# A change to a kernel

A Trainium2 kernel in Tile for eight cores. Each change is traced through the code before it is run; then its result is given, and at the end why.

## The inputs

From the reference program:

~~~python
kernel_name = 'mk_adaln_d1_jaxref_r8_333ef6'
~~~

The reference program's inputs, by name, type and shape, before any split over the cores:

~~~text
L0_attn_x: bfloat16 [16, 256, 128]
L0_attn_A_log: bfloat16 [64]
L0_attn_WB: bfloat16 [64, 128]
L0_attn_bB: bfloat16 [64]
L0_attn_WC: bfloat16 [64, 128]
L0_attn_bC: bfloat16 [64]
L0_attn_Wd: bfloat16 [1, 128]
L0_attn_bd: bfloat16 [1]
L0_attn_Wo: bfloat16 [128, 64]
L0_attn_bo: bfloat16 [128]
L0_ffn_centroids: bfloat16 [64, 128]
L0_ffn_expert_biases: bfloat16 [64]
L0_ffn_Ws_up: bfloat16 [128, 64]
L0_ffn_Ws_down: bfloat16 [64, 128]
L0_ffn_W_up: bfloat16 [64, 128, 64]
L0_ffn_W_down: bfloat16 [64, 64, 128]
L0_c: bfloat16 [16, 128]
L0_wmod: bfloat16 [128, 768]
~~~

## The kernel

This version passes the check below.

~~~python
import concourse.bass as bass
import concourse.tile as tile
from concourse import mybir
from concourse.masks import make_identity
from concourse.libnrt import PhysicalAddress, get_dma_mask_from_physical, logical_to_physical_core_id
F32 = mybir.dt.float32
BF16 = mybir.dt.bfloat16
ACT = mybir.ActivationFunctionType
ALU = mybir.AluOpType
AX = mybir.AxisListType
EPS_LN = 1e-5
EPS = 1e-6
def input_shard_spec():
    ax = ("core_a", "core_b", "hbm")
    return {"L0_attn_x": (ax, None, None), "L0_c": (ax, None)}
def kernel(tc, ins, outs):
    nc = tc.nc
    V, S, G, T = nc.vector, nc.scalar, nc.gpsimd, nc.tensor
    x = ins["L0_attn_x"]
    out = outs[0]
    ET = mybir.EngineType
    with (
        tc.tile_pool(name="w", bufs=1) as wp,
        tc.tile_pool(name="a", bufs=1) as ap,
        tc.tile_pool(name="dram", bufs=1, space=bass.MemoryType.DRAM) as dp,
        tc.tile_pool(name="pu", bufs=2, space=bass.MemoryType.PSUM) as pu,
        tc.tile_pool(name="px", bufs=1, space=bass.MemoryType.PSUM) as px,
        tc.tile_pool(name="pm", bufs=2, space=bass.MemoryType.PSUM) as pm,
        nc.allow_non_contiguous_dma("small weights"),
        tc.manual_schedule(engines={ET.PE, ET.Activation, ET.DVE, ET.Pool, ET.SP}),
    ):
        def sb(shape, dt, name):
            return wp.tile(shape, dt, name=name)
        def col(name):
            return ins[name].rearrange("(n o) -> n o", o=1)
        x_sb = sb([128, 2, 2, 128], BF16, "x_sb")
        xv = x.rearrange("b (c p j) d -> b p c (j d)", c=2, j=2)
        cT = sb([128, 2], BF16, "cT")
        wmod = sb([128, 768], BF16, "wmod")
        wstk = sb([128, 128], BF16, "wstk")
        wo = sb([128, 64], BF16, "wo")
        eb1 = sb([1, 64], BF16, "eb1")
        wsu = sb([128, 64], BF16, "wsu")
        wsd = sb([64, 128], BF16, "wsd")
        wup = sb([128, 64, 64], BF16, "wup")
        wdn = sb([128, 32, 128], BF16, "wdn")
        wdn_src = ins["L0_ffn_W_down"].rearrange("(q a) f d -> (a f) q d", a=2)
        wup_src = ins["L0_ffn_W_up"].rearrange("e d f -> d e f")
        cWd, cbd, cA, cbB, cbo = (sb([128, 1], BF16, n) for n in ("cWd", "cbd", "cA", "cbB", "cbo"))
        def twice(t):
            return t.rearrange("(b p) ... -> b p ...", b=2)
        for b in range(2):
            (nc.sync if b == 0 else nc.gpsimd).dma_start(out=x_sb[b * 64:(b + 1) * 64].rearrange("p c j d -> p c (j d)"), in_=xv[b])
        nc.scalar.dma_start(out=cT[:], in_=ins["L0_c"].rearrange("b d -> d b"))
        nc.scalar.dma_start(out=wmod[:], in_=ins["L0_wmod"][:, :])
        nc.sync.dma_start(out=wstk[0:64, :], in_=ins["L0_attn_WB"][:, :])
        nc.sync.dma_start(out=wstk[64:128, :], in_=ins["L0_ffn_centroids"][:, :])
        nc.sync.dma_start(out=cWd[:], in_=ins["L0_attn_Wd"].rearrange("o n -> n o"))
        nc.sync.dma_start(out=cbd[:], in_=ins["L0_attn_bd"].rearrange("(o n) -> o n", o=1).to_broadcast([128, 1]))
        for a in range(2):
            nc.sync.dma_start(out=cA[a * 64:(a + 1) * 64, :], in_=col("L0_attn_A_log"))
        nc.sync.dma_start(out=wo[:], in_=ins["L0_attn_Wo"][:, :])
        for a in range(2):
            nc.sync.dma_start(out=cbB[a * 64:(a + 1) * 64, :], in_=col("L0_attn_bB"))
        nc.sync.dma_start(out=cbo[:], in_=col("L0_attn_bo"))
        nc.sync.dma_start(out=eb1[:], in_=ins["L0_ffn_expert_biases"].rearrange("(o n) -> o n", o=1))
        nc.sync.dma_start(out=wsu[:], in_=ins["L0_ffn_Ws_up"][:, :])
        nc.sync.dma_start(out=wsd[:], in_=ins["L0_ffn_Ws_down"][:, :])
        for i in range(4):
            nc.sync.dma_start(out=wup[:, i * 16:(i + 1) * 16, :], in_=wup_src[:, i * 16:(i + 1) * 16, :])
        for i in range(2):
            nc.sync.dma_start(out=wdn[:, i * 16:(i + 1) * 16, :], in_=wdn_src[:, i * 16:(i + 1) * 16, :])
        S.preload_act_table_set("silu_and_others")
        idf = sb([128, 128], F32, "idf")
        make_identity(nc, idf[:])
        junk = sb([128, 512], BF16, "junk")
        V.memset(junk[:], 0.0)
        lneps = sb([128, 1], F32, "lneps")
        V.memset(lneps[:], -13.815510557964274)
        tiny = sb([128, 1], F32, "tiny")
        V.memset(tiny[:], 1e-12)
        mhalf = sb([128, 2], F32, "mhalf")
        V.memset(mhalf[:], -0.5)
        ones64 = sb([64, 64], BF16, "ones64")
        V.memset(ones64[:], 1.0)
        ones1 = sb([1, 128], BF16, "ones1")
        V.memset(ones1[:], 1.0)
        cum = ap.tile([128, 257], F32, name="cum")
        V.memset(cum[:, 0:1], 0.0)
        idb = sb([128, 128], BF16, "idb")
        V.tensor_copy(out=idb[:], in_=idf[:])
        warm_ps = px.tile([128, 512], F32, name="warm_ps", tag="y0")
        def warm(n, cols=512, t=None):
            t = warm_ps if t is None else t
            for _ in range(n):
                T.matmul(t[:, 0:cols], lhsT=junk[:, 0:128], rhs=junk[:, 0:cols], start=True, stop=True)
        warm(9)
        st1 = sb([128, 2, 2, 6], F32, "st1")
        mv1 = sb([128, 2, 2, 2], F32, "mv1")
        r1 = sb([128, 2, 2], F32, "r1")
        def stats(src, st, mv, r, c):
            for j in range(2):
                V.bn_stats(out=st[:, c, j, :], in_=src(j))
            for j in range(2):
                V.bn_aggr(out=mv[:, c, j, :], in_=st[:, c, j, :])
            V.tensor_scalar(out=r[:, c, :], in0=mv[:, c, :, 1], scalar1=EPS_LN, scalar2=None, op0=ALU.add)
            G.tensor_tensor(out=r[:, c, :], in0=r[:, c, :], in1=mhalf[:], op=ALU.pow)
        sc = sb([128, 2], F32, "sc")
        hl = sb([128, 4], BF16, "hl")
        S.activation(sc[:], cT[:], ACT.Silu)
        S.activation(hl[:, 0:2], cT[:], ACT.Silu)
        S.preload_act_table_set("softplus")
        G.tensor_tensor(out=hl[:, 2:4], in0=sc[:], in1=hl[:, 0:2], op=ALU.subtract)
        h1 = [[sb([128, 128], F32, f"h1{c}{j}") for j in range(2)] for c in range(2)]
        h1T = [[sb([128, 64, 2], F32, f"h1T{c}{b}") for b in range(2)] for c in range(2)]
        mod = sb([128, 6, 2], F32, "mod")
        ca1 = sb([128, 2], F32, "ca1")
        mb = [pu.tile([128, 2, 512], F32, name=f"mb{b}", tag="up") for b in range(2)]
        h1T_ps = [[mb[b][:, 0, 0:128].rearrange("p (j t) -> p j t", j=2) for b in range(2)], None]
        wt_ps = px.tile([128, 128], BF16, name="wt_ps", tag="y1")
        mod_ps = pm.tile([128, 6, 2], F32, name="mod_ps", tag="m")
        wbT = sb([128, 64], F32, "wbT")
        cen2 = sb([128, 2, 64], F32, "cen2")
        wdr = sb([128, 64], F32, "wdr")
        def norm1(c):
            for j in range(2):
                V.tensor_scalar(out=h1[c][j][:], in0=x_sb[:, c, j, :], scalar1=mv1[:, c, j, 0:1], scalar2=r1[:, c, j:j + 1],
                                op0=ALU.subtract, op1=ALU.mult)
        def tr1(c):
            if c == 1:
                t = [pm.tile([128, 2, 64], F32, name=f"h1p{b}", tag="m") for b in range(2)]
                h1T_ps[1] = [t[0][:], t[1][:]]
            for b in range(2):
                for j in range(2):
                    T.transpose(h1T_ps[c][b][:, j], h1[c][j][b * 64:(b + 1) * 64, :], idf[b * 64:(b + 1) * 64, b * 64:(b + 1) * 64])
        def evac1(c, b):
            if (c, b) == (1, 0):
                V.tensor_scalar(out=h1T[c][b][:].rearrange("p t j -> p j t"), in0=h1T_ps[c][b],
                                scalar1=ca1[:, b:b + 1], scalar2=mod[:, 0, b:b + 1], op0=ALU.mult, op1=ALU.add)
            else:
                S.activation(h1T[c][b][:].rearrange("p t j -> p j t"), h1T_ps[c][b], ACT.Identity,
                             bias=mod[:, 0, b:b + 1], scale=ca1[:, b:b + 1])
        for c in range(2):
            stats(lambda j: x_sb[:, c, j, :], st1, mv1, r1, c)
        T.transpose(wt_ps[:], wstk[:], idb[:])
        S.copy(out=wbT[:], in_=wt_ps[:, 0:64])
        for i in (1, 0, 2, 3, 4, 5):
            for k in range(2):
                T.matmul(mod_ps[:, i, :], lhsT=wmod[:, i * 128:(i + 1) * 128], rhs=hl[:, 2 * k:2 * k + 2], start=(k == 0), stop=(k == 1))
        S.activation(ca1[:], mod_ps[:, 1, :], ACT.Identity, bias=1.0)
        S.copy(out=mod[:], in_=mod_ps[:])
        norm1(0)
        G.tensor_copy(out=wdr[:], in_=cWd[:].to_broadcast([128, 64]))
        colf = sb([128, 3], F32, "colf")
        G.tensor_copy(out=colf[:, 0:1], in_=cbd[:])
        tr1(0)
        warm(2, 256)
        norm1(1)
        for b in range(2):
            evac1(0, b)
        Ap = sb([128, 1], F32, "Ap")
        S.activation(Ap[:], cA[:], ACT.Softplus)
        tr1(1)
        warm(1, 256)
        for b in range(2):
            evac1(1, b)
        for i in range(2):
            V.tensor_copy(out=cen2[:, i, :], in_=wt_ps[:, 64:128])
        db = pu.tile([128, 2, 512], F32, name="db", tag="up")
        db1 = pu.tile([128, 2, 512], F32, name="db1", tag="up")
        dl_ps, bt_ps = [db[:, 0, 0:128], db1[:, 0, 0:128]], [db[:, 1, 0:128], db1[:, 1, 0:128]]
        dlt = ap.tile([128, 256], F32, name="dlt")
        cs = [slice(c * 128, (c + 1) * 128) for c in range(2)]
        def proj(dst, w, c):
            for b in range(2):
                T.matmul(dst[c][b * 64:(b + 1) * 64, :], lhsT=w[:], rhs=h1T[c][b][:].rearrange("p t j -> p (t j)"),
                         start=True, stop=True)
        proj(dl_ps, wdr, 0)
        warm(1, 256)
        S.activation(dlt[:, cs[0]], dl_ps[0], ACT.Softplus, bias=colf[:, 0:1])
        proj(dl_ps, wdr, 1)
        warm(1, 256)
        S.activation(dlt[:, cs[1]], dl_ps[1], ACT.Softplus, bias=colf[:, 0:1])
        proj(bt_ps, wbT, 1)
        proj(bt_ps, wbT, 0)
        S.preload_act_table_set("exp_and_others")
        A = sb([128, 1], F32, "A")
        Ah = sb([128, 1], F32, "Ah")
        cb1 = sb([128, 2], F32, "cb1")
        G.tensor_scalar(out=cb1[:], in0=mod[:, 4, :], scalar1=1.0, scalar2=None, op0=ALU.add)
        gm = mod[:].rearrange("p (h i) b -> p h i b", h=2)[:, :, 2, :]
        gs = sb([128, 2, 2], F32, "gs")
        G.tensor_scalar(out=gs[:], in0=gm, scalar1=0.0, scalar2=2.0, op0=ALU.is_ge, op1=ALU.mult)
        G.tensor_scalar(out=gs[:], in0=gs[:], scalar1=-1.0, scalar2=None, op0=ALU.add)
        gx = sb([128, 2, 2], F32, "gx")
        G.tensor_tensor(out=gx[:], in0=gs[:], in1=gm, op=ALU.mult)
        G.tensor_scalar(out=gx[:], in0=gx[:], scalar1=0.25, scalar2=None, op0=ALU.max)
        gt = sb([128, 2, 2], F32, "gt")
        G.tensor_tensor(out=gt[:], in0=gs[:], in1=gx[:], op=ALU.mult)
        wos = sb([128, 2, 64], F32, "wos")
        G.tensor_tensor(out=wos[:], in0=wo[:].unsqueeze(1).to_broadcast([128, 2, 64]),
                        in1=gt[:, 0, :].unsqueeze(2).to_broadcast([128, 2, 64]), op=ALU.mult)
        G.tensor_copy(out=colf[:, 2:3], in_=cbo[:])
        gabo = sb([128, 2], F32, "gabo")
        G.tensor_scalar(out=gabo[:], in0=gt[:, 0, :], scalar1=colf[:, 2:3], scalar2=None, op0=ALU.mult)
        G.tensor_copy(out=colf[:, 1:2], in_=cbB[:])
        bcol = sb([128, 2, 2, 64], F32, "bcol")
        G.tensor_copy(out=bcol[:, 0], in_=gabo[:].unsqueeze(2).to_broadcast([128, 2, 64]))
        G.tensor_copy(out=bcol[:, 1], in_=gt[:, 1, :].unsqueeze(2).to_broadcast([128, 2, 64]))
        woT_ps = pm.tile([128, 128], F32, name="woT_ps", tag="m")
        T.transpose(woT_ps[:], wos[:].rearrange("p b n -> p (b n)"), idf[:])
        gb_ps = pm.tile([128, 128], F32, name="gb_ps", tag="m")
        T.matmul(gb_ps[:], lhsT=bcol[:, 1].rearrange("p b t -> p (b t)"), rhs=idf[:], start=True, stop=True)
        def a_t(nm):
            return [ap.tile([128, 128], F32, name=f"{nm}{c}") for c in range(2)]
        th, E_, Ct, C2, t1, t2, rd, z, ss = (a_t(n) for n in ("th", "E_", "Ct", "C2", "t1", "t2", "rd", "z", "ss"))
        Q = [ap.tile([128, 64, 2], F32, name=f"Q{c}") for c in range(2)]
        V.tensor_tensor_scan(out=cum[:, 1:129], data0=dlt[:, cs[0]], data1=dlt[:, cs[0]],
                             initial=0.0, op0=ALU.add, op1=ALU.bypass)
        V.tensor_scalar(out=A[:], in0=Ap[:], scalar1=-1.0, scalar2=None, op0=ALU.mult)
        V.tensor_scalar(out=Ah[:], in0=Ap[:], scalar1=-0.5, scalar2=None, op0=ALU.mult)
        V.tensor_tensor_scan(out=cum[:, 129:257], data0=dlt[:, cs[1]], data1=dlt[:, cs[1]],
                             initial=cum[:, 128:129], op0=ALU.add, op1=ALU.bypass)
        iA = sb([128, 1], F32, "iA")
        V.tensor_scalar(out=iA[:], in0=A[:], scalar1=EPS, scalar2=None, op0=ALU.add)
        V.reciprocal(out=iA[:], in_=iA[:])
        btS = ap.tile([128, 128], F32, name="btS")
        V.tensor_scalar(out=btS[:], in0=bt_ps[1], scalar1=colf[:, 1:2], scalar2=None, op0=ALU.add)
        woT = sb([128, 128], F32, "woT")
        V.tensor_copy(out=woT[:], in_=woT_ps[:])
        x2_ps = [px.tile([128, 2, 128], F32, name=f"x2_ps{c}", tag=f"y{c}") for c in range(2)]
        S.activation(E_[0][:], dlt[:, cs[0]], ACT.Exp, scale=A[:])
        S.activation(th[0][:], dlt[:, cs[0]], ACT.Tanh, scale=Ah[:])
        S.activation(Ct[0][:], cum[:, cs[0]], ACT.Exp, scale=A[:])
        S.activation(E_[1][:], dlt[:, cs[1]], ACT.Exp, scale=A[:])
        S.activation(th[1][:], dlt[:, cs[1]], ACT.Tanh, scale=Ah[:])
        S.activation(Ct[1][:], cum[:, cs[1]], ACT.Exp, scale=A[:])
        S.preload_act_table_set("sigmoid_and_others")
        G.tensor_tensor(out=C2[0][:], in0=Ct[0][:], in1=Ct[0][:], op=ALU.mult)
        G.tensor_scalar(out=t1[1][:], in0=E_[1][:], scalar1=1.0, scalar2=None, op0=ALU.add)
        G.tensor_tensor(out=t1[1][:], in0=t1[1][:], in1=th[1][:], op=ALU.mult)
        G.tensor_scalar(out=t1[1][:], in0=t1[1][:], scalar1=1.0, scalar2=-1.0, op0=ALU.add, op1=ALU.add)
        G.tensor_tensor(out=t2[1][:], in0=t1[1][:], in1=btS[:], op=ALU.mult)
        S.activation(rd[1][:], cum[:, cs[1]], ACT.Sigmoid, scale=Ap[:], bias=lneps[:])
        S.activation(C2[1][:], Ct[1][:], ACT.Square)
        gbB = sb([128, 128], F32, "gbB")
        S.copy(out=gbB[:], in_=gb_ps[:])
        S.preload_act_table_set("silu_and_others")
        for c in range(2):
            T.matmul(x2_ps[c][:], lhsT=idb[:], rhs=x_sb[:, c], start=True, stop=False, skip_group_check=True)
            T.matmul(x2_ps[c][:], lhsT=bcol[:, 0].rearrange("p b t -> p (b t)"), rhs=idf[:].unsqueeze(1).to_broadcast([128, 2, 128]),
                     start=False, stop=False, skip_group_check=True)
        wm0 = pm.tile([128, 512], F32, name="wm0", tag="m")
        def q_mm(c):
            for j in range(2):
                for b in range(2):
                    T.matmul(x2_ps[c][b * 64:(b + 1) * 64, j, :], lhsT=Q[c][b * 64:(b + 1) * 64, :, j], rhs=woT[b * 64:(b + 1) * 64, :],
                             start=False, stop=(j == 1), skip_group_check=True)
        def w_a(c):
            V.scalar_tensor_tensor(out=t1[c][:], in0=E_[c][:], scalar=1.0, in1=th[c][:], op0=ALU.add, op1=ALU.mult)
        def w_b(c):
            V.tensor_scalar(out=t1[c][:], in0=t1[c][:], scalar1=1.0, scalar2=-1.0, op0=ALU.add, op1=ALU.add)
        def w_c(c):
            V.scalar_tensor_tensor(out=t2[c][:], in0=bt_ps[c], scalar=colf[:, 1:2], in1=t1[c][:], op0=ALU.add, op1=ALU.mult)
        def s_b(c):
            V.tensor_tensor_scan(out=ss[c][:], data0=z[c][:], data1=z[c][:],
                                 initial=0.0 if c == 0 else ss[0][:, 127:128], op0=ALU.add, op1=ALU.bypass)
        def s_c(c):
            V.scalar_tensor_tensor(out=Q[c][:].rearrange("p t j -> p (t j)"), in0=ss[c][:], scalar=iA[:], in1=C2[c][:],
                                   op0=ALU.mult, op1=ALU.mult)
        w_a(0)
        w_b(0)
        V.tensor_scalar(out=rd[0][:], in0=Ct[0][:], scalar1=EPS, scalar2=None, op0=ALU.add)
        w_c(0)
        V.reciprocal(out=rd[0][:], in_=rd[0][:])
        V.tensor_mul(out=z[0][:], in0=t2[0][:], in1=rd[0][:])
        s_b(0)
        s_c(0)
        warm(3, t=wm0)
        q_mm(0)
        warm(2, 384, t=wm0)
        V.scalar_tensor_tensor(out=z[1][:], in0=rd[1][:], scalar=1.0 / EPS, in1=t2[1][:], op0=ALU.mult, op1=ALU.mult)
        s_b(1)
        s_c(1)
        q_mm(1)
        sel = sb([32, 16, 128], BF16, "sel")
        G.tensor_copy(out=sel[:].rearrange("e q (a f) -> e (q a) f", a=2), in_=idf[0:32, 0:32].unsqueeze(2).to_broadcast([32, 32, 64]))
        st2 = sb([128, 2, 2, 6], F32, "st2")
        mv2 = sb([128, 2, 2, 2], F32, "mv2")
        r2 = sb([128, 2, 2], F32, "r2")
        x2 = [sb([128, 2, 128], F32, f"x2{c}") for c in range(2)]
        h2 = [[sb([128, 128], F32, f"h2{c}{j}") for j in range(2)] for c in range(2)]
        h2T = [sb([128, 2, 2, 64], F32, f"h2T{c}") for c in range(2)]
        h2Tb = sb([128, 2, 2, 2, 64], BF16, "h2Tb")
        def ln2_a(c):
            stats(lambda j: x2_ps[c][:, j, :], st2, mv2, r2, c)
            S.copy(out=x2[c][:], in_=x2_ps[c][:])
        def ln2_b(c):
            for j in range(2):
                V.tensor_scalar(out=h2[c][j][:], in0=x2[c][:, j, :], scalar1=mv2[:, c, j, 0:1], scalar2=r2[:, c, j:j + 1],
                                op0=ALU.subtract, op1=ALU.mult)
        h2T_ps = [None, None]
        def ln2_t(c):
            if c == 0:
                hb_ = [pu.tile([128, 2, 512], F32, name=f"hb{b}", tag="up") for b in range(2)]
                t = [hb_[b][:, 0, 0:128].rearrange("p (j t) -> p j t", j=2) for b in range(2)]
            else:
                h_ = pm.tile([128, 2, 2, 64], F32, name="h2T_ps", tag="m")
                h2T_ps[c] = [h_[:, :, b] for b in range(2)]
                for j in range(2):
                    T.transpose(h_[:, j].rearrange("p b t -> p (b t)"), h2[c][j][:], idf[:])
                return
            h2T_ps[c] = t
            for b in range(2):
                for j in range(2):
                    T.transpose(t[b][:, j], h2[c][j][b * 64:(b + 1) * 64, :], idf[b * 64:(b + 1) * 64, b * 64:(b + 1) * 64])
        def ln2_e(c, b):
            if (c, b) == (0, 1):
                S.activation(h2T[c][:, :, b, :], h2T_ps[c][b], ACT.Identity, bias=mod[:, 3, b:b + 1], scale=cb1[:, b:b + 1])
            else:
                V.tensor_scalar(out=h2T[c][:, :, b, :], in0=h2T_ps[c][b],
                                scalar1=cb1[:, b:b + 1], scalar2=mod[:, 3, b:b + 1], op0=ALU.mult, op1=ALU.add)
        sg = sb([128, 2, 2, 64], F32, "sg")
        sx = sb([128, 2, 2, 64], F32, "sx")
        rx = sb([128, 2, 2, 64], F32, "rx")
        m8 = sb([128, 2, 2, 8], F32, "m8")
        br = sb([128, 2, 2, 64], F32, "br")
        w_ = sb([128, 2, 2, 64], BF16, "w_")
        ws = sb([128, 2, 2], F32, "ws")
        cwT = sb([64, 2, 256], BF16, "cwT")
        cwd = [dp.tile([64, 256], BF16, name=f"cwd{c}") for c in range(2)]
        cwb = sb([128, 2, 32, 256], BF16, "cwb")
        ebz = sb([1, 2, 64], BF16, "ebz")
        G.memset(ebz[:, 0], 0.0)
        G.tensor_copy(out=ebz[:, 1], in_=eb1[:])
        def aff_b(c):
            af_ps = px.tile([128, 2, 2, 64], F32, name="af_ps", tag=f"y{c}")
            T.matmul(af_ps[:].rearrange("t j h e -> t j (h e)"), lhsT=ones1[:],
                     rhs=ebz[:].rearrange("o h e -> o (h e)").unsqueeze(1).to_broadcast([1, 2, 128]), start=True, stop=False,
                     skip_group_check=True)
            return af_ps
        def aff(c, af_ps):
            for j in range(2):
                T.matmul(af_ps[:, j], lhsT=h2T[c][:, j].rearrange("p b t -> p (b t)"), rhs=cen2[:], start=False, stop=(j == 1),
                         skip_group_check=True)
        def sig_act(c, af_ps):
            S.activation(sx[:, c], af_ps[:, :, 0, :], ACT.Silu, bias=tiny[:])
        def sig_a(c, af_ps):
            V.tensor_scalar(out=rx[:, c], in0=af_ps[:, :, 0, :], scalar1=1e-12, scalar2=None, op0=ALU.add)
        def sig_b(c):
            V.reciprocal(out=rx[:, c], in_=rx[:, c])
        def sig_c(c):
            V.scalar_tensor_tensor(out=sg[:, c], in0=rx[:, c], scalar=3.0e38, in1=sx[:, c], op0=ALU.min, op1=ALU.mult)
        def route_m(c, af_ps):
            for j in range(2):
                V.max(out=m8[:, c, j, :], in_=af_ps[:, j, 1, :])
            for j in range(2):
                V.match_replace(out=br[:, c, j, :], in_to_replace=m8[:, c, j, :], in_values=af_ps[:, j, 1, :], imm_value=-3.0e38)
        def route_a(c):
            V.scalar_tensor_tensor(out=w_[:, c], in0=br[:, c], scalar=-2.0e38, in1=sg[:, c], op0=ALU.is_le, op1=ALU.mult)
        def route_n(c):
            V.tensor_reduce(out=ws[:, c], in_=w_[:, c], axis=AX.X, op=ALU.add)
            V.tensor_scalar(out=ws[:, c], in0=ws[:, c], scalar1=1e-8, scalar2=None, op0=ALU.add)
            V.reciprocal(out=ws[:, c], in_=ws[:, c])
        cps = [None]
        def route_b(c, full=True):
            cwT_ps = pm.tile([64, 2, 128], BF16, name="cwT_ps", tag="m")
            for j in range(2):
                T.transpose(cwT_ps[:, j, :], w_[:, c, j, :], idb[:])
            cps[0] = cwT_ps
            if full:
                route_c(c)
        def route_c(c):
            V.tensor_copy(out=cwT[:, c], in_=cps[0][:].rearrange("e j t -> e (j t)"))
            nc.sync.dma_start(out=cwd[c][:], in_=cwT[:, c])
        def spread1(c, q0, q1, a):
            src = cwd[c][:].rearrange("(o q a) t -> o q a t", a=2, o=1)[:, q0:q1, a, :]
            nc.sync.dma_start(out=cwb[a * 64:(a + 1) * 64, c, q0:q1, :], in_=src.to_broadcast([64, q1 - q0, 256]))
        def spread(c, qs):
            for q0, q1 in zip(qs[:-1], qs[1:]):
                for a in range(2):
                    spread1(c, q0, q1, a)
        wm = pm.tile([128, 512], F32, name="wm", tag="m")
        ln2_a(0)
        warm(3, t=wm)
        ln2_a(1)
        ln2_b(0)
        ln2_t(0)
        ln2_e(0, 0)
        ln2_e(0, 1)
        S.copy(out=h2Tb[:, 0], in_=h2T[0][:])
        warm(1, 256, t=wm)
        af0 = aff_b(0)
        aff(0, af0)
        ln2_b(1)
        mine = sb([128, 2, 2, 128], BF16, "mine")
        ev = [sb([128, 8, 256], BF16, f"ev{c}") for c in range(2)]
        sl = sb([128, 2, 33, 256], BF16, "sl")
        wup2 = wup[:].rearrange("p (q a) f -> p q (a f)", a=2)
        rhs = [h2Tb[:, c].rearrange("p j b t -> p (j b t)") for c in range(2)]
        y_ps = [px.tile([128, 2, 128], F32, name=f"y_ps{c}", tag=f"y{c}") for c in range(2)]
        yj = [[y_ps[0][:, 0], y_ps[0][:, 1]], [y_ps[1][:, 0], None]]
        def up(i):
            c, q0 = i // 8, (i % 8) * 4
            u = pu.tile([128, 4, 256], F32, name="u", tag="up")
            for q in range(4):
                T.matmul(u[:, q, :], lhsT=wup2[:, q0 + q, :], rhs=rhs[c], start=True, stop=True)
            S.activation(sl[:, c, q0:q0 + 4, :], u[:], ACT.Silu)
        def mul(i):
            c, q0 = i // 8, (i % 8) * 4
            V.tensor_mul(out=sl[:, c, q0:q0 + 4, :], in0=sl[:, c, q0:q0 + 4, :], in1=cwb[:, c, q0:q0 + 4, :])
        def down(i, js=((0, 1),)):
            c, q0 = i // 8, (i % 8) * 4
            for jj in js:
                for q in range(q0, q0 + 4):
                    for j in jj:
                        T.matmul(yj[c][j], lhsT=sl[:, c, q, j * 128:(j + 1) * 128], rhs=wdn[:, q, :],
                                 start=(q == 0 and (c == 1 or j == 0)), stop=(q == 31 and (c == 1 or j == 1)), skip_group_check=True)
        def shared_up(c):
            ups = pm.tile([64, 256], F32, name="ups", tag="m")
            T.matmul(ups[:], lhsT=wsu[:], rhs=rhs[c], start=True, stop=True)
            S.activation(sl[0:64, c, 32, :], ups[:], ACT.Silu)
        def shared_mul(c):
            s_ps = pm.tile([64, 256], F32, name="s_ps", tag="m")
            T.matmul(s_ps[:], lhsT=ones64[:], rhs=cwT[:, c], start=True, stop=True)
            V.scalar_tensor_tensor(out=sl[0:64, c, 32, :], in0=s_ps[:], scalar=1e-8, in1=sl[0:64, c, 32, :], op0=ALU.add, op1=ALU.mult)
        def shared_down(c):
            for j in range(2):
                T.matmul(yj[c][j], lhsT=sl[0:64, c, 32, j * 128:(j + 1) * 128], rhs=wsd[:], start=False, stop=False,
                         skip_group_check=True)
        grB = sb([128, 2, 2, 128], F32, "grB")
        def prep(c):
            for j in range(2):
                G.tensor_scalar(out=grB[:, c, j], in0=gbB[:], scalar1=ws[:, c, j:j + 1], scalar2=None, op0=ALU.mult)
        def finish(c, js=(0, 1)):
            for j in js:
                yg = ap.tile([128, 128], F32, name=f"yg{c}{j}")
                V.tensor_tensor(out=yg[:], in0=yj[c][j], in1=grB[:, c, j], op=ALU.mult)
                V.tensor_add(out=mine[:, c, j], in0=yg[:], in1=x2[c][:, j])
        NB = 2
        def bc(i, hs=(0, 1)):
            for h in hs:
                b_ps = pm.tile([128, 2, 256], F32, name="b_ps", tag="m")
                q0 = i * 4 + h * 2
                for q in range(2):
                    T.matmul(b_ps[:, q, :], lhsT=sel[:, q0 + q, :], rhs=cwT[0:32, 0], start=True, stop=True)
                V.tensor_mul(out=sl[:, 0, q0:q0 + 2, :], in0=sl[:, 0, q0:q0 + 2, :], in1=b_ps[:])
        route_m(0, af0)
        sig_a(0, af0)
        up(0)
        ln2_t(1)
        sig_act(0, af0)
        af1 = aff_b(1)
        for b in range(2):
            ln2_e(1, b)
        G.tensor_copy(out=h2Tb[:, 1], in_=h2T[1][:])
        up(1)
        up(2)
        aff(1, af1)
        sig_b(0)
        sig_c(0)
        route_a(0)
        route_m(1, af1)
        up(3)
        route_b(0)
        sig_a(1, af1)
        for c in range(2):
            G.memset(ev[c][:], 0.0)
        spread(0, (8, 16))
        spread1(0, 16, 24, 0)
        sig_act(1, af1)
        sig_b(1)
        up(4)
        bc(0, (0,))
        sig_c(1)
        bc(0, (1,))
        route_a(1)
        up(5)
        up(6)
        bc(1)
        down(0)
        up(7)
        route_b(1)
        spread1(0, 16, 24, 1)
        spread(0, (24, 32))
        spread(1, (0, 8, 16, 24, 32))
        down(1)
        up(8)
        mul(2)
        shared_up(0)
        shared_up(1)
        mul(3)
        up(9)
        down(2)
        shared_mul(0)
        mul(4)
        down(3)
        mul(5)
        up(10)
        route_n(0)
        prep(0)
        shared_mul(1)
        down(4)
        mul(6)
        shared_down(0)
        up(11)
        down(5)
        mul(7)
        route_n(1)
        prep(1)
        yj[1][1] = pm.tile([128, 128], F32, name="yj11", tag="m")[:]
        for i in range(12, 16):
            up(i)
            mul(i - 4)
            down(i - 6)
            if i == 14:
                shared_down(1)
        finish(0, (0,))
        mul(12)
        down(10)
        mul(13)
        down(11)
        finish(0, (1,))
        mul(14)
        down(12)
        mul(15)
        down(13)
        for j in range(2):
            down(14, ((j,),))
            down(15, ((j,),))
            finish(1, (j,))
        ov = out.rearrange("(r b) (c p j) d -> b c p r (j d)", b=2, c=2, j=2)
        with tc.collective(replica_groups=[list(range(8))], shared_outs=[ev[0][:], ev[1][:]], sems=2) as cc:
            for arm in tc.SwitchCoreId([ET.Pool]):
                rank = arm.logical % 8
                src = arm.pa.phys
                dst = logical_to_physical_core_id(arm.logical - rank, arm.node_id_4, trn_type="TRN2")
                pa = PhysicalAddress.from_phys(dst, node_id=arm.node_id_4)
                legal = get_dma_mask_from_physical(src, dst)
                mask = legal
                total = sum(bin(get_dma_mask_from_physical(logical_to_physical_core_id(arm.logical - rank + r, arm.node_id_4,
                                                                                       trn_type="TRN2"), dst)).count("1")
                            for r in range(8))
                for c in range(2):
                    cc.remote_dma(ev[c][:, rank], mine[:, c].rearrange("p j d -> p (j d)"), remote_sem=cc.sems[c],
                                  pid=pa.pnc, routing_id=pa.rid, dma_engine_mask=mask)
                if rank == 0:
                    for c in range(2):
                        cc.wait_inc(cc.sems[c], total, acquire=[ev[c][:]])
        for c in range(2):
            for b, eng in ((0, nc.sync), (1, nc.scalar)):
                eng.dma_start(out=ov[b, c], in_=ev[c][b * 64:(b + 1) * 64])
~~~

## The check

Each version is built for the chip and then run in the instruction-level simulator with its race detector on. The run must end, and the outputs must be finite and agree with the reference within bounds. A version can fail by a data race, a semaphore race, a deadlock, NaN or inf, wrong values, a read of memory that it has not written, or a refusal by the build. The simulator fills memory that was never written with NaN and refuses most reads of bytes that still belong to an earlier tile. Tile gives a tile its slot at its first write; tiles of one tag take their slots in the order in which the code first writes them, while other ready work may be reordered; a deadlock over slots is found when the kernel is built. The race detector takes semaphore waits and drains, with what follows from them, as order. Queue order serves between TensorE's matmuls and transposes, except in the row-tile case below; on another engine it does not order a compute instruction's write after an earlier compute instruction's read, whatever the distance. It also counts as data races, when nothing orders them, two engines on one PSUM bank and 32-partition quadrant, reads included; two matmuls from different row tiles of one tiling mode into one bank and quadrant; and two Pool instructions in which different Q7 cores both read or both write the same 16 partitions, the cores being counted from each operand's start partition. A wait on an engine's compute instruction covers its earlier compute instructions. Most reads of SBUF or PSUM bytes last written under another tensor's name are refused, padding included.

## Change 1, to the kernel above

~~~diff
--- before.py
+++ after.py
@@ -89,6 +89,12 @@
         V.memset(cum[:, 0:1], 0.0)
         idb = sb([128, 128], BF16, "idb")
         V.tensor_copy(out=idb[:], in_=idf[:])
+        zp = [[sb([128, 128], BF16, f"zp{j}{t}") for t in range(2)] for j in range(2)]
+        for j in range(2):
+            for t in range(2):
+                V.memset(zp[j][t][:], 0.0)
+                V.tensor_copy(out=zp[j][t][:].rearrange("q (b h k) -> q b h k", b=2, h=2)[:, :, t],
+                              in_=idb[:].rearrange("q (b h k) -> q b h k", b=2, h=2)[:, :, j])
         warm_ps = px.tile([128, 512], F32, name="warm_ps", tag="y0")
         def warm(n, cols=512, t=None):
             t = warm_ps if t is None else t
@@ -214,7 +220,7 @@
         def a_t(nm):
             return [ap.tile([128, 128], F32, name=f"{nm}{c}") for c in range(2)]
         th, E_, Ct, C2, t1, t2, rd, z, ss = (a_t(n) for n in ("th", "E_", "Ct", "C2", "t1", "t2", "rd", "z", "ss"))
-        Q = [ap.tile([128, 64, 2], F32, name=f"Q{c}") for c in range(2)]
+        Q = a_t("Q")
         V.tensor_tensor_scan(out=cum[:, 1:129], data0=dlt[:, cs[0]], data1=dlt[:, cs[0]],
                              initial=0.0, op0=ALU.add, op1=ALU.bypass)
         V.tensor_scalar(out=A[:], in0=Ap[:], scalar1=-1.0, scalar2=None, op0=ALU.mult)
@@ -227,7 +233,7 @@
         btS = ap.tile([128, 128], F32, name="btS")
         V.tensor_scalar(out=btS[:], in0=bt_ps[1], scalar1=colf[:, 1:2], scalar2=None, op0=ALU.add)
         woT = sb([128, 128], F32, "woT")
-        V.tensor_copy(out=woT[:], in_=woT_ps[:])
+        V.tensor_scalar(out=woT[:], in0=woT_ps[:], scalar1=iA[:], scalar2=None, op0=ALU.mult)
         x2_ps = [px.tile([128, 2, 128], F32, name=f"x2_ps{c}", tag=f"y{c}") for c in range(2)]
         S.activation(E_[0][:], dlt[:, cs[0]], ACT.Exp, scale=A[:])
         S.activation(th[0][:], dlt[:, cs[0]], ACT.Tanh, scale=Ah[:])
@@ -247,14 +253,17 @@
         S.copy(out=gbB[:], in_=gb_ps[:])
         S.preload_act_table_set("silu_and_others")
         for c in range(2):
-            T.matmul(x2_ps[c][:], lhsT=idb[:], rhs=x_sb[:, c], start=True, stop=False, skip_group_check=True)
+            for j in range(2):
+                for t in range(2):
+                    T.matmul(x2_ps[c][:, j], lhsT=zp[j][t][:], rhs=x_sb[:, c, t, :], start=(j == 0 and t == 0), stop=False,
+                             skip_group_check=True)
             T.matmul(x2_ps[c][:], lhsT=bcol[:, 0].rearrange("p b t -> p (b t)"), rhs=idf[:].unsqueeze(1).to_broadcast([128, 2, 128]),
                      start=False, stop=False, skip_group_check=True)
         wm0 = pm.tile([128, 512], F32, name="wm0", tag="m")
         def q_mm(c):
             for j in range(2):
                 for b in range(2):
-                    T.matmul(x2_ps[c][b * 64:(b + 1) * 64, j, :], lhsT=Q[c][b * 64:(b + 1) * 64, :, j], rhs=woT[b * 64:(b + 1) * 64, :],
+                    T.matmul(x2_ps[c][b * 64:(b + 1) * 64, j, :], lhsT=Q[c][b * 64:(b + 1) * 64, j * 64:(j + 1) * 64], rhs=woT[b * 64:(b + 1) * 64, :],
                              start=False, stop=(j == 1), skip_group_check=True)
         def w_a(c):
             V.scalar_tensor_tensor(out=t1[c][:], in0=E_[c][:], scalar=1.0, in1=th[c][:], op0=ALU.add, op1=ALU.mult)
@@ -266,8 +275,9 @@
             V.tensor_tensor_scan(out=ss[c][:], data0=z[c][:], data1=z[c][:],
                                  initial=0.0 if c == 0 else ss[0][:, 127:128], op0=ALU.add, op1=ALU.bypass)
         def s_c(c):
-            V.scalar_tensor_tensor(out=Q[c][:].rearrange("p t j -> p (t j)"), in0=ss[c][:], scalar=iA[:], in1=C2[c][:],
-                                   op0=ALU.mult, op1=ALU.mult)
+            V.tensor_tensor(out=Q[c][:].rearrange("p (j s k) -> p j k s", j=2, s=2),
+                            in0=ss[c][:].rearrange("p (j k s) -> p j k s", j=2, s=2),
+                            in1=C2[c][:].rearrange("p (j k s) -> p j k s", j=2, s=2), op=ALU.mult)
         w_a(0)
         w_b(0)
         V.tensor_scalar(out=rd[0][:], in0=Ct[0][:], scalar1=EPS, scalar2=None, op0=ALU.add)
@@ -394,7 +404,7 @@
         aff(0, af0)
         ln2_b(1)
         mine = sb([128, 2, 2, 128], BF16, "mine")
-        ev = [sb([128, 8, 256], BF16, f"ev{c}") for c in range(2)]
+        ev = [sb([32, 16, 2, 256], BF16, "ev0")] + [sb([32, 16, 256], BF16, f"ev1{j}") for j in range(2)]
         sl = sb([128, 2, 33, 256], BF16, "sl")
         wup2 = wup[:].rearrange("p (q a) f -> p q (a f)", a=2)
         rhs = [h2Tb[:, c].rearrange("p j b t -> p (j b t)") for c in range(2)]
@@ -464,8 +474,6 @@
         up(3)
         route_b(0)
         sig_a(1, af1)
-        for c in range(2):
-            G.memset(ev[c][:], 0.0)
         spread(0, (8, 16))
         spread1(0, 16, 24, 0)
         sig_act(1, af1)
@@ -529,24 +537,29 @@
             down(14, ((j,),))
             down(15, ((j,),))
             finish(1, (j,))
-        ov = out.rearrange("(r b) (c p j) d -> b c p r (j d)", b=2, c=2, j=2)
-        with tc.collective(replica_groups=[list(range(8))], shared_outs=[ev[0][:], ev[1][:]], sems=2) as cc:
+        ov = out.rearrange("r (c j k s) d -> c k r j (s d)", c=2, j=2, s=2)
+        with tc.collective(replica_groups=[list(range(8))], shared_outs=[e[:] for e in ev], sems=3) as cc:
             for arm in tc.SwitchCoreId([ET.Pool]):
                 rank = arm.logical % 8
                 src = arm.pa.phys
                 dst = logical_to_physical_core_id(arm.logical - rank, arm.node_id_4, trn_type="TRN2")
                 pa = PhysicalAddress.from_phys(dst, node_id=arm.node_id_4)
-                legal = get_dma_mask_from_physical(src, dst)
-                mask = legal
-                total = sum(bin(get_dma_mask_from_physical(logical_to_physical_core_id(arm.logical - rank + r, arm.node_id_4,
-                                                                                       trn_type="TRN2"), dst)).count("1")
-                            for r in range(8))
-                for c in range(2):
-                    cc.remote_dma(ev[c][:, rank], mine[:, c].rearrange("p j d -> p (j d)"), remote_sem=cc.sems[c],
-                                  pid=pa.pnc, routing_id=pa.rid, dma_engine_mask=mask)
+                mask = get_dma_mask_from_physical(src, dst)
+                total = 4 * sum(bin(get_dma_mask_from_physical(logical_to_physical_core_id(arm.logical - rank + r, arm.node_id_4,
+                                                                                           trn_type="TRN2"), dst)).count("1")
+                                for r in range(8))
+                for i in range(3):
+                    for b in range(2):
+                        for t in range(2):
+                            ks = slice(b * 64 + t * 32, b * 64 + t * 32 + 32)
+                            if i == 0:
+                                o, m = ev[0][:, rank * 2 + b, :, t * 128:(t + 1) * 128], mine[ks, 0]
+                            else:
+                                o, m = ev[i][:, rank * 2 + b, t * 128:(t + 1) * 128], mine[ks, 1, i - 1]
+                            cc.remote_dma(o, m, remote_sem=cc.sems[i], pid=pa.pnc, routing_id=pa.rid, dma_engine_mask=mask)
                 if rank == 0:
-                    for c in range(2):
-                        cc.wait_inc(cc.sems[c], total, acquire=[ev[c][:]])
-        for c in range(2):
-            for b, eng in ((0, nc.sync), (1, nc.scalar)):
-                eng.dma_start(out=ov[b, c], in_=ev[c][b * 64:(b + 1) * 64])
+                    for i in range(3):
+                        cc.wait_inc(cc.sems[i], total, acquire=[ev[i][:]])
+        nc.sync.dma_start(out=ov[0], in_=ev[0][:])
+        for j in range(2):
+            (nc.scalar if j == 0 else nc.sync).dma_start(out=ov[1][:, :, j], in_=ev[1 + j][:])
~~~

### Trace

1. The hunks in order.
 - `zp[j][t]`: four bf16 [128,128] tiles, zeroed, with 32-column blocks copied from `idb`.
 - `Q`: becomes plain [128,128].
 - `woT`: now carries the factor `iA`.
 - `x2_ps`: four matmuls through `zp` replace one identity matmul per c (tags y0 and y1).
 - `q_mm`: takes contiguous 64-column slices of `Q`.
 - `s_c`: loses `iA` and permutes columns.
 - `ev`: from two [128,8,256] tiles to `ev0` [32,16,2,256] plus `ev10` and `ev11` [32,16,256].
 - `G.memset(ev[c][:], 0.0)`: removed for both c.
 - Collective: three semaphores, twelve remote DMAs per core, `total` multiplied by 4, and new output views.

2. Is the permutation in `zp` right? The destination block `[:, :, t]` is columns b*64+t*32+k. The source block `[:, :, j]` is identity columns b*64+j*32+k. So output row b*64+t*32+k takes input row b*64+j*32+k. With `x_sb[:, c, t, :]` as moving operand that is token c*128+2(j*32+k)+t, which equals c*128+j*64+2k+t. At j=0, t=0, k=0 this gives token 0; at j=1, t=0, k=5, token 74; at j=1, t=1, k=31, token 127. All 128 tokens are hit once. Both memset and copy precede the matmuls in the text, and Tile places the semaphores for that dependency.

3. Does the PSUM accumulation survive? `x2_ps[c]` is 2*128*4 = 1024 bytes, in one bank. Only the matmul with j=0, t=0 has `start`; its 128 output partitions cover all four quadrants, so the bits of the entire bank clear. (0,1) then adds on columns 0–127. (1,0) finds clear bits on columns 128–255 and overwrites; (1,1) adds. The Trainium skill's PSUM page describes exactly this clear-once scheme for disjoint columns of a bank. Bias and `q_mm` then add everywhere.

4. Does `Q` match the same order? `h1T` holds t then j, so columns of `ss` are in token order, col = j*64+2k+s. `s_c` reads them as `(j k s)` and writes `(j s k)`: token 74 (j=1, k=5, s=0) goes to column 64+0+5 = 69. `q_mm` with j=1 takes columns 64..127, so column 69 lands on row 5 of its half, as in step 2. Every operand has three free dimensions with an fp32 SBUF address; out strides are 64, 1, 32. The engine's two-source form takes three 3-D patterns, which fits when the partition is counted apart.

5. Is `iA` ready for `woT`? `V.reciprocal(out=iA[:], in_=iA[:])` stands above it. The rows of `woT` are (b n), and `A` is per (b n) because `cA` fills both halves. The factor moves from the rows of `Q` to the rows of `woT`, the contraction index, so the product is unchanged. The input is the single PSUM tensor `woT_ps`, which is allowed.

6. Is the middle of the kernel indifferent to the token order? `bcol` is constant per b. Normalisation, routing, experts and `finish` use rows and slots consistently: h2T columns (j b t) return as row b*64+t of slot j. Residual `x2[c][:, j]` is in the same order. Closed.

7. Space: `ev` grows from 8192 to 32768 bytes per partition and `zp` adds 1024. The large others are `cwb` 32768, `sl` 33792, `wup` and `wdn` 16384 together; with the remaining tiles the total is about 165 KB against roughly 208 KiB usable. No pressure.

8. Semaphore counts. For each i a core sends b×t = 4 DMAs, and the receiver's `total` is 4 times the sum over eight senders. The earlier version sent one DMA per semaphore and waited for the plain sum. The counts agree. The shapes agree too: `ev[0][:, rank*2+b, :, t*128:(t+1)*128]` is [32,2,128], as is `mine[ks, 0]`; for i=1,2 both sides are [32,128].

9. Do the outputs index correctly? `ov[0]` is k, r, j, (s d) = [32,16,2,256], equal to `ev[0]`; `ov[1][:, :, j]` is [32,16,256]. The last DMA is four-dimensional on the DRAM side (32768 = 4*8192 with count 2 does not merge). Whether the builder limits this is not visible, so it is not used for the verdict.

10. Who writes `ev` before its first read? On rank 0, slots rank*2+b cover 0..15, with both t halves and all j, on partitions 0..31. Every byte is written remotely and `cc.wait_inc(..., acquire=[ev[i][:]])` precedes the reads. On rank 0 nothing is missing.

11. And on ranks 1 to 7? Every sender's destination is `logical_to_physical_core_id(arm.logical - rank, ...)`, which is rank 0. So rank 3's own `ev` tiles receive no remote write. `finish` writes `mine`, never `ev`. The only local write was `G.memset(ev[c][:], 0.0)`, now removed.

12. Do those ranks read `ev`? `nc.sync.dma_start(out=ov[0], in_=ev[0][:])` and the two others stand outside the `SwitchCoreId` arms and outside `if rank == 0`, so all eight cores run them. On rank 3 the first one reads 32 partitions of 16384 bytes that nothing has written under `ev0` or any other name. `shared_outs` names the tiles, but no printed line stores data in them on that core. The bytes are the simulator's NaN fill.

13. Weighing. Compute permutation, accumulation, counts and rank 0's output close cleanly. The read in step 12 happens on seven cores on every schedule. The expected first failure is that read of never-written SBUF. The uncertainty is whether the check looks at the other ranks' unwritten copies at all, and whether a plain DMA read of them is refused.

Verdict before the run: it reads memory that it has not written, or goes out of bounds (chance of passing: 23 in 100).

### Result

The version was refused by the build.

~~~text
AssertionError: expected contiguous dims after the partition dim: ap=[[8192, 32], [256, 2], [1, 128]]
~~~

## Trying a fix

The build refuses an SBUF operand of `cc.remote_dma` whose dims after the partition dim are not one contiguous run. In `ev[0][:, rank * 2 + b, :, t * 128:(t + 1) * 128]`, 8192 is the row of `ev0` (16*2*256) over 32 partitions; 256 with count 2 steps j, and each j gives only 128 elements. The change's `i == 0` branch set this off. The peer slices of `ev10` and `ev11` are single runs. The repair sends one DMA per j, so semaphore 0 must gain twice `total`; this keeps the output order of `ev0`. Its four-dimensional store, likely under a dimension limit, is cut by j too. Of steps 11 and 12 this also holds: ranks 1 to 7 read never-written `ev` tiles, because the memsets were removed; that removal is itself a fault, so the zeroing returns for the three new tiles.

~~~diff
--- before.py
+++ after.py
@@ -475,4 +475,6 @@
         route_b(0)
         sig_a(1, af1)
+        for e in ev:
+            G.memset(e[:], 0.0)
         spread(0, (8, 16))
         spread1(0, 16, 24, 0)
@@ -553,13 +555,14 @@
                         for t in range(2):
                             ks = slice(b * 64 + t * 32, b * 64 + t * 32 + 32)
-                            if i == 0:
-                                o, m = ev[0][:, rank * 2 + b, :, t * 128:(t + 1) * 128], mine[ks, 0]
-                            else:
-                                o, m = ev[i][:, rank * 2 + b, t * 128:(t + 1) * 128], mine[ks, 1, i - 1]
-                            cc.remote_dma(o, m, remote_sem=cc.sems[i], pid=pa.pnc, routing_id=pa.rid, dma_engine_mask=mask)
+                            for j in ((0, 1) if i == 0 else (i - 1,)):
+                                if i == 0:
+                                    o, m = ev[0][:, rank * 2 + b, j, t * 128:(t + 1) * 128], mine[ks, 0, j]
+                                else:
+                                    o, m = ev[i][:, rank * 2 + b, t * 128:(t + 1) * 128], mine[ks, 1, j]
+                                cc.remote_dma(o, m, remote_sem=cc.sems[i], pid=pa.pnc, routing_id=pa.rid, dma_engine_mask=mask)
                 if rank == 0:
                     for i in range(3):
-                        cc.wait_inc(cc.sems[i], total, acquire=[ev[i][:]])
-        nc.sync.dma_start(out=ov[0], in_=ev[0][:])
+                        cc.wait_inc(cc.sems[i], total * (2 if i == 0 else 1), acquire=[ev[i][:]])
         for j in range(2):
+            nc.sync.dma_start(out=ov[0][:, :, j], in_=ev[0][:, :, j])
             (nc.scalar if j == 0 else nc.sync).dma_start(out=ov[1][:, :, j], in_=ev[1 + j][:])
~~~

Every remote operand is now 32 partitions of one 128-element run. Semaphore 0 receives eight DMAs per sender against a doubled total, the others four. The stores have three dimensions, and every core writes its `ev` tiles before reading them. No space is added. What remains is some unseen limit on sends between different start partitions, or a value error in the permutation that the refusal hid; both look less likely than a pass. Chance of passing: 77 in 100.

The patched version passed the check.

The run confirms that the patched version builds and passes; it was not run on a chip. The patch cures the fault for the check. No run tested the restored memsets or the split store alone, so "that removal is itself a fault" is unproven as a failure, and "likely under a dimension limit" was a guess. It gives up the removed zeroing and sends sixteen pushes per core instead of twelve. Ordering `ev0` with t outside j would keep twelve.

## Why change 1 failed

The rule comes from the message: the asserting builder step wants the dims after the partition dim to form one contiguous run. The message names no call, but no other printed operand has this pattern, and the code passes this one only to `cc.remote_dma`. Before the change `ev[c][:, rank]` was one run of 256 elements per partition, which met the rule.

On a chip. The build refuses this version, so no program exists and nothing reaches a chip.

The trace in hindsight. Step 8 is where the fault was missed. Its counts and shapes are right, but it compared the destination with `mine[ks, 0]` by shape only, [32,2,128] on both sides, and never wrote out the steps. The destination has a gap of 128 elements between its two runs, while the source is one run of 256. The printed code held a warning: the kernel before the change flattened the source with `rearrange("p j d -> p (j d)")` and pushed one run per partition. The assertion itself is not printed before the run, so the gap could only raise the question. Step 9 asked about dimensions for the output DMA and not for the remote one. It also misnames that DMA: the four-dimensional store is the first one, `nc.sync.dma_start(out=ov[0], in_=ev[0][:])`, while the last ones, to `ov[1][:, :, j]`, have three dimensions.

Steps 11 to 13 named a different fault: ranks 1 to 7 read `ev` that nothing there wrote. The build stopped first, so step 13's expected first failure and the verdict were wrong, and whether that read fails the check is not shown. The patched version does not have it, through lines that are separate from the cut by j: `for e in ev:` with `G.memset(e[:], 0.0)` writes all three tiles on every core.

To carry over. When a change reshapes the buffer that a remote DMA writes, write out each operand's [step, count] pairs and check that the dims after the partition form one run; equal shapes on both sides do not show it.
